# Two residual matrix products per batch element, selected by adapter and condition

A Trainium2 kernel in raw Bass, and a series of changes to it. Each change is traced through the code, then its result is given.

The kernel sorts 64 batch elements by adapter into 16 to 22 tiles of four slots each; the vector and tensor engines build the slot table, the row indices and the `meta` entries. For each tile the GPSIMD queue gathers rows of `x` and `w1`, `stage1` multiplies four chunks of `x` by a block-diagonal matrix holding the condition weights plus identity, and `stage2` multiplies the result by the adapter weight plus identity. The scalar engine rounds each `u` and weight into a high part and the vector engine subtracts to get the low part, so `stage2` sums three products per chunk in PSUM. The scalar engine copies the finished tile to `z_tile`, and the GPSIMD queue scatters it to `out`. The five engine programs run independently, ordered only by counted semaphores; the first tile is handled in two halves, with its last two chunks of `u` in `u_last_ps`.

## The reference

~~~python
import numpy as np
import jax
import jax.numpy as jnp
def _softmax(x, axis=-1):
    return jax.nn.softmax(x, axis=axis)
def _gelu(x):
    return jax.nn.gelu(x, approximate=True)
def _silu(x):
    return jax.nn.silu(x)
def _sigmoid(x):
    return jax.nn.sigmoid(x)
def _layernorm(x, axis=-1, eps=1e-05):
    m = jnp.mean(x, axis=axis, keepdims=True)
    v = jnp.var(x, axis=axis, keepdims=True)
    return (x - m) / jnp.sqrt(v + eps)
def _scatter_add(tgt, idx, src, axis=0):
    return tgt.at[idx].add(src)
def _segment_sum(src, seg, n):
    return jax.ops.segment_sum(src, seg, n)
kernel_name = 'mk_cond_resid_d2_seqx_r8_4d8286'
def setup_inputs(seed: int=0):
    np.random.seed(seed)
    _w = jnp.asarray
    def _rec_inputs():
        import jax
        import jax.numpy as jnp
        _rk = jax.random.key(seed)
        x = -0.000125 + 0.9999 * jax.random.normal(jax.random.fold_in(_rk, 1), (64, 32, 512), jnp.float32)
        _lenS = 32 - jax.random.randint(jax.random.fold_in(_rk, 7), (64,), 0, max(1, 32 // 4) + 1, jnp.int32)
        _lenS2 = 32 - jax.random.randint(jax.random.fold_in(_rk, 8), (64,), 0, max(1, 32 // 4) + 1, jnp.int32)
        itok_B_3_7 = jax.random.randint(jax.random.fold_in(_rk, 11), (64,), 3, 8, jnp.int32)
        itok_B_0_15 = jax.random.randint(jax.random.fold_in(_rk, 12), (64,), 0, 16, jnp.int32)
        return (x, itok_B_3_7, itok_B_0_15)
    x, itok_B_3_7, itok_B_0_15 = _rec_inputs()
    def _L0_cond_setup():
        import jax, jax.numpy as jnp
        import numpy as np
        MAX_LORAS, OUT, IN = (8, 512, 512)
        B, S = (4, 256)
        key = jax.random.key(seed)
        k1, k2, k3 = jax.random.split(key, 3)
        x = jax.random.normal(k1, (B, S, IN), dtype=jnp.float32)
        weight = jax.random.normal(k2, (MAX_LORAS, OUT, IN), dtype=jnp.float32) * 0.02
        adapter_ids = jax.random.randint(k3, (B,), 0, MAX_LORAS, dtype=jnp.int32)
        return {'x': x, 'weight': weight, 'adapter_ids': adapter_ids}
    _L0_cond_all = _L0_cond_setup()
    _L0_cond_in = {k: v for k, v in _L0_cond_all.items() if k in ('weight',)}
    del _L0_cond_all
    def _L1_cond_setup():
        import jax, jax.numpy as jnp
        import numpy as np
        B, C, T = (64, 32, 512)
        S, D = (16, 32)
        key = jax.random.key(seed)
        k1, k2, k3 = jax.random.split(key, 3)
        x = jax.random.normal(k1, (B, C, T), dtype=jnp.float32)
        condition = jax.random.randint(k2, (B,), 0, S, dtype=jnp.int64)
        bound = float(np.sqrt(6.0 / C))
        weights = jax.random.uniform(k3, (S, C, D), dtype=jnp.float32, minval=-bound, maxval=bound)
        return {'x': x, 'condition': condition, 'weights': weights}
    _L1_cond_all = _L1_cond_setup()
    _L1_cond_in = {k: v for k, v in _L1_cond_all.items() if k in ('weights',)}
    del _L1_cond_all
    return {'x': x, 'itok_B_3_7': itok_B_3_7, 'itok_B_0_15': itok_B_0_15, 'L0_cond_weight': _L0_cond_in['weight'], 'L1_cond_weights': _L1_cond_in['weights']}
def reference(x, itok_B_3_7, itok_B_0_15, L0_cond_weight, L1_cond_weights):
    import jax
    import jax.numpy as jnp
    def _L0_cond_ref(x, weight, adapter_ids):
        import jax, jax.numpy as jnp
        import numpy as np
        MAX_LORAS, OUT, IN = (8, 512, 512)
        B, S = (4, 256)
        w = weight[adapter_ids]
        return jnp.einsum('bsi,boi->bso', x, w)
    def _L1_cond_ref(x, condition, weights):
        import jax, jax.numpy as jnp
        import numpy as np
        B, C, T = (64, 32, 512)
        S, D = (16, 32)
        W = weights[condition]
        return jnp.einsum('bct,bcd->bdt', x, W)
    x = x + _L0_cond_ref(x, L0_cond_weight, itok_B_3_7)
    x = x + _L1_cond_ref(x, itok_B_0_15, L1_cond_weights)
    return x
_drawn_inputs = setup_inputs
def setup_inputs(seed=0):
    import zlib
    import numpy as np
    out = dict(_drawn_inputs(seed))
    spreads = {}
    factors = {}
    for name, (base, spread) in spreads.items():
        noise = np.random.default_rng([zlib.crc32(name.encode()), seed]).standard_normal(out[name].shape)
        drawn = base * np.exp(spread * noise) if base else spread * noise
        out[name] = jnp.asarray(drawn.astype(out[name].dtype))
    for name, factor in factors.items():
        out[name] = (out[name] * factor).astype(out[name].dtype)
    return out
~~~

## The kernel

This version passes the check below.

~~~python
from contextlib import ExitStack
import concourse.bass as bass
import numpy as np
from concourse import mybir
F32 = mybir.dt.float32
BF16 = mybir.dt.bfloat16
F32R = mybir.dt.float32r
I32 = mybir.dt.int32
U32 = mybir.dt.uint32
ALU = mybir.AluOpType
AX = mybir.AxisListType
P = 128
BATCH, CH, STEPS = 64, 32, 512
ADAPTERS, CONDS = 8, 16
ROWS = BATCH * CH
SLOTS = P // CH
CHUNKS = STEPS // P
MIN_TILES = BATCH // SLOTS
MAX_TILES = (BATCH + ADAPTERS * (SLOTS - 1)) // SLOTS
GROUP = 4
WARM_UP = 16
LOOPS = (MIN_TILES - GROUP) // GROUP
C_SLOT = 0
C_BEFORE = C_SLOT + MAX_TILES * SLOTS
C_XROW = C_BEFORE + BATCH
C_WROW = C_XROW + 1
C_IDENT = C_WROW + 1
C_MASK = C_IDENT + P
C_BLOCK = C_MASK + SLOTS
C_END = C_BLOCK + CH
I_ADAPTER, I_COND, I_ALL = C_IDENT, C_IDENT + 1, C_IDENT + 2
HEAD = I_ALL + BATCH
M_USED = 0
M_N_USED = M_USED + ADAPTERS
M_N_TILES = M_N_USED + 1
M_PLACE = M_N_TILES + 1
M_NEW = M_PLACE + MAX_TILES
M_END = M_NEW + MAX_TILES
def constants():
    c = np.zeros((P, C_END), np.float32)
    row = np.arange(P)
    c[:, C_SLOT:C_BEFORE] = np.arange(MAX_TILES * SLOTS)
    c[:, C_BEFORE:C_XROW] = np.arange(BATCH) < row[:, None]
    c[:, C_XROW] = ROWS + row % CH
    c[:, C_WROW] = row % CH
    c[:, C_IDENT:C_MASK] = np.eye(P)
    c[:, C_MASK:C_BLOCK] = row[:, None] // CH == np.arange(SLOTS)
    c[:, C_BLOCK:C_END] = row[:, None] % CH == np.arange(CH)
    return c
def build(nc, x, head, w0, w1, const, out):
    with ExitStack() as ctx:
        def sb(name, shape, dt=F32):
            return ctx.enter_context(nc.sbuf_tensor(name, shape, dt))
        def sem(name):
            return ctx.enter_context(nc.semaphore(name))
        w_raw = sb("w_raw", [P, GROUP, CHUNKS * STEPS])
        w_hi = sb("w_hi", [P, ADAPTERS, CHUNKS * STEPS], F32R)
        w_lo = sb("w_lo", [P, ADAPTERS, CHUNKS * STEPS], F32R)
        x_tile = sb("x_tile", [P, GROUP, STEPS])
        w1_rows = sb("w1_rows", [P, GROUP, CH])
        w1_eye = sb("w1_eye", [P, 2, CH])
        block = sb("block", [P, 2, P])
        u_hi = sb("u_hi", [P, 2, CHUNKS * P], F32R)
        u_lo = sb("u_lo", [P, 2, CHUNKS * P], F32R)
        z_tile = sb("z_tile", [P, 2, STEPS])
        head_sb = sb("head_sb", [P, HEAD], I32)
        const_sb = sb("const_sb", [P, C_END - C_IDENT])
        ones = sb("ones", [BATCH, P], BF16)
        zeros = sb("zeros", [P, STEPS], BF16)
        ones_row = sb("ones_row", [P, ADAPTERS])
        onehot = sb("onehot", [BATCH, ADAPTERS], BF16)
        below = sb("below", [BATCH, ADAPTERS])
        same_before = sb("same_before", [BATCH, BATCH])
        rank = sb("rank", [BATCH, 1])
        batch_at = sb("batch_at", [BATCH, SLOTS, P], BF16)
        cond_at = sb("cond_at", [BATCH, SLOTS, P], BF16)
        tiles = sb("tiles", [P, ADAPTERS], I32)
        tiles_end = sb("tiles_end", [1, ADAPTERS])
        present = sb("present", [1, ADAPTERS])
        places_end = sb("places_end", [1, ADAPTERS])
        named = sb("named", [1, ADAPTERS])
        at_place = sb("at_place", [1, ADAPTERS, ADAPTERS])
        base_terms = sb("base_terms", [BATCH, ADAPTERS])
        base = sb("base", [BATCH, 1])
        in_slot = sb("in_slot", [BATCH, MAX_TILES * SLOTS], BF16)
        x_index = sb("x_index", [P, MAX_TILES], U32)
        w1_index = sb("w1_index", [P, MAX_TILES], U32)
        last_tile = sb("last_tile", [1, 1])
        act_dummy = sb("act_dummy", [1, 1])
        tile_no = sb("tile_no", [1, MAX_TILES])
        ended = sb("ended", [1, MAX_TILES, ADAPTERS])
        later_place = sb("later_place", [1, MAX_TILES])
        meta = sb("meta", [1, M_END], I32)
        counts_ps = ctx.enter_context(nc.psum_tensor("counts_ps", [P, ADAPTERS], F32))
        batch_ps = ctx.enter_context(nc.psum_tensor("batch_ps", [P, MAX_TILES], F32))
        cond_ps = ctx.enter_context(nc.psum_tensor("cond_ps", [P, MAX_TILES], F32))
        u_last_ps = ctx.enter_context(nc.psum_tensor("u_last_ps", [P, CHUNKS // 2 * P], F32))
        u_ps = [ctx.enter_context(nc.psum_tensor(f"u_ps{i}", [P, CHUNKS * P], F32)) for i in range(2)]
        z_ps = [ctx.enter_context(nc.psum_tensor(f"z_ps{i}", [P, STEPS], F32)) for i in range(2)]
        head_landed = sem("head_landed")
        rest_landed = sem("rest_landed")
        chunk_landed = [sem(f"chunk_landed{i}") for i in range(CHUNKS)]
        weight_landed = [sem(f"weight_landed{i}") for i in range(ADAPTERS)]
        weights_in = sem("weights_in")
        x_landed = [sem(f"x_landed{i}") for i in range(GROUP)]
        w1_landed = [sem(f"w1_landed{i}") for i in range(GROUP)]
        rows_asked = sem("rows_asked")
        rows_zeroed = sem("rows_zeroed")
        table_step = sem("table_step")
        zeros_set = sem("zeros_set")
        onehot_ready = sem("onehot_ready")
        counts_ready = sem("counts_ready")
        in_slot_ready = sem("in_slot_ready")
        batch_ready = sem("batch_ready")
        cond_ready = sem("cond_ready")
        zeroed = sem("zeroed")
        cond_zeroed = sem("cond_zeroed")
        batch_at_ready = sem("batch_at_ready")
        cond_at_ready = sem("cond_at_ready")
        used_ready = sem("used_ready")
        index_ready = sem("index_ready")
        meta_ready = sem("meta_ready")
        eye_added = sem("eye_added")
        w_hi_ready = sem("w_hi_ready")
        w_split = sem("w_split")
        w1_eye_ready = sem("w1_eye_ready")
        block_ready = sem("block_ready")
        u_ready = sem("u_ready")
        u_hi_ready = sem("u_hi_ready")
        u_split = sem("u_split")
        u_half_ready = sem("u_half_ready")
        u_hi_half_ready = sem("u_hi_half_ready")
        u_half_split = sem("u_half_split")
        z_ready = sem("z_ready")
        z_copied = sem("z_copied")
        z_stored = [sem(f"z_stored{i}") for i in range(2)]
        def const_of(start, width, rows=P):
            if start < C_IDENT:
                return head_sb[0:rows, start:start + width].bitcast(F32)
            return const_sb[0:rows, start - C_IDENT:start - C_IDENT + width]
        def id_of(start, width=1):
            return head_sb[0:BATCH, start:start + width]
        def entry(eng, at, largest, least=0):
            return eng.value_load(meta[0:1, at:at + 1] if isinstance(at, int) else meta[0:1, bass.ds(at, 1)],
                                  min_val=least, max_val=largest)
        def chunk_of(parts, k, c):
            at = slice(c * STEPS, (c + 1) * STEPS)
            return parts[:, k, at] if isinstance(k, int) else parts[:, bass.ds(k, 1), at].squeeze(1)
        def chunk_count(k, c):
            return k * CHUNKS + (c + 1)
        def first_for(eng, g, r):
            return entry(eng, M_NEW + GROUP * g + r, ADAPTERS - 1)
        first_half, last_half = slice(0, CHUNKS // 2 * P), slice(CHUNKS // 2 * P, CHUNKS * P)
        def slot_rows(at):
            rows = at[:].rearrange("b j (i c) -> b (j i) c", c=CH)
            return rows[:, 0:SLOTS * SLOTS:SLOTS + 1, :]
        def known(g, r, least):
            return not isinstance(g, int) or GROUP * g + r >= least
        def pair_uses(g, r):
            return 2 * g + r // 2
        prog = ctx.enter_context(nc.Block())
        @prog.sync
        def _(sp):
            sp.dma_start(head_sb[:], head).then_inc(head_landed, 16)
            sp.dma_start(const_sb[:], const).then_inc(rest_landed, 16)
            sp.wait_ge(used_ready, 1)
            which = entry(sp, M_USED, ADAPTERS - 1)
            for c in range(CHUNKS):
                sp.dma_start(chunk_of(w_raw, 0, c),
                             w0[bass.ds(which, 1), :, c * STEPS:(c + 1) * STEPS].rearrange("a p n -> p (a n)")
                             ).then_inc(chunk_landed[c], 16)
            sp.wait_ge(meta_ready, 1)
            n_used = entry(sp, M_N_USED, ADAPTERS, 1)
            def pass_on(k):
                sp.wait_ge(weight_landed[k], 32)
                sp.sem_inc(weights_in, 1)
            def load_from(k):
                with sp.If(n_used > k):
                    if k >= GROUP:
                        sp.wait_ge(w_split, chunk_count(k - GROUP, CHUNKS - 1))
                    which = entry(sp, M_USED + k, ADAPTERS - 1)
                    for h in range(2):
                        if k == 1 or h == 0:
                            sp.wait_ge(rows_asked, 2 + h if k == 1 else k + 2)
                        half = slice(h * CHUNKS // 2 * STEPS, (h + 1) * CHUNKS // 2 * STEPS)
                        sp.dma_start(w_raw[:, k % GROUP, half],
                                     w0[bass.ds(which, 1), :, half].rearrange("a p n -> p (a n)")
                                     ).then_inc(weight_landed[k], 16)
                    if k > 1:
                        pass_on(k - 1)
                    if k + 1 < ADAPTERS:
                        load_from(k + 1)
                    else:
                        pass_on(k)
                if k > 1:
                    with sp.Else():
                        pass_on(k - 1)
            load_from(1)
        @prog.gpsimd
        def _(pool):
            nc.gpsimd.memset(batch_at[:], 0.0).then_inc(zeroed, 1)
            nc.gpsimd.memset(ones[:], 1.0)
            pool.wait_ge(zeroed, 1)
            nc.gpsimd.iota(slot_rows(batch_at), pattern=[[0, SLOTS], [0, CH]], base=-BATCH,
                           channel_multiplier=1,
                           allow_small_or_imprecise_dtypes=True).then_inc(batch_at_ready, 1)
            nc.gpsimd.memset(x_tile[:], 0.0).then_inc(rows_zeroed, 1)
            pool.wait_ge(rows_zeroed, 1)
            def gather_x(t):
                if t >= GROUP:
                    pool.wait_ge(u_ready, t - GROUP + 1)
                nc.gpsimd.indirect_dma_start(
                    x_tile[:, t % GROUP, :], None, x,
                    bass.IndirectOffsetOnAxis(ap=x_index[:, t:t + 1], axis=0),
                    bounds_check=ROWS - 1, oob_is_err=False,
                    engine_sem=rows_asked).then_inc(x_landed[t % GROUP], 16)
            def gather_w1(t):
                if t >= GROUP:
                    pool.wait_ge(w1_eye_ready, t - GROUP + 1)
                nc.gpsimd.indirect_dma_start(
                    w1_rows[:, t % GROUP, :], None, w1,
                    bass.IndirectOffsetOnAxis(ap=w1_index[:, t:t + 1], axis=0),
                    bounds_check=CONDS * CH - 1, oob_is_err=False).then_inc(w1_landed[t % GROUP], 16)
            def scatter(t):
                pool.wait_ge(z_copied, t + 1)
                nc.gpsimd.indirect_dma_start(
                    out, bass.IndirectOffsetOnAxis(ap=x_index[:, t:t + 1], axis=0),
                    z_tile[:, t % 2, :], None,
                    bounds_check=ROWS - 1, oob_is_err=False).then_inc(z_stored[t % 2], 16)
            def step(t):
                gather_w1(t + GROUP)
                gather_x(t + GROUP)
                if t >= 1:
                    scatter(t - 1)
            def from_tile(t):
                def finish():
                    for last in range(t - 1, t + GROUP):
                        scatter(last)
                    for parity in range(2):
                        pool.wait_ge(z_stored[parity], 16 * ((t + GROUP + 1 - parity) // 2))
                if t + GROUP == MAX_TILES:
                    finish()
                    return
                with pool.If(n_tiles > t + GROUP):
                    step(t)
                    from_tile(t + 1)
                with pool.Else():
                    finish()
            pool.wait_ge(index_ready, 1)
            gather_w1(0)
            pool.wait_ge(index_ready, 2)
            gather_x(0)
            for t in range(1, GROUP):
                gather_w1(t)
                gather_x(t)
            for t in range(MIN_TILES - GROUP):
                step(t)
            pool.wait_ge(meta_ready, 1)
            n_tiles = entry(pool, M_N_TILES, MAX_TILES, MIN_TILES)
            from_tile(MIN_TILES - GROUP)
        @prog.scalar
        def _(act):
            act.wait_ge(zeros_set, 1)
            nc.scalar.copy(act_dummy[:], zeros[0:1, 0:1])
            act.wait_ge(cond_zeroed, 1)
            act.wait_ge(head_landed, 16)
            nc.scalar.copy(slot_rows(cond_at),
                           id_of(I_COND).unsqueeze(2).broadcast_to([BATCH, SLOTS, CH])).then_inc(cond_at_ready, 1)
            def chunk_hi(k, c):
                nc.scalar.copy(chunk_of(w_hi, k, c), chunk_of(w_raw, k % GROUP, c)).then_inc(w_hi_ready, 1)
            def hi_of(k):
                with act.If(k > 0):
                    act.wait_ge(eye_added, k + CHUNKS)
                    for c in range(CHUNKS):
                        chunk_hi(k, c)
            def u_high(g, r):
                act.wait_ge(u_ready, GROUP * g + r + 1)
                nc.scalar.copy(u_hi[:, r % 2, :], u_ps[r % 2][:]).then_inc(u_hi_ready, 1)
            def z_out(g, r):
                act.wait_ge(z_ready, GROUP * g + r + 1)
                if known(g, r, 2):
                    act.wait_ge(z_stored[r % 2], 16 * pair_uses(g, r))
                nc.scalar.copy(z_tile[:, r % 2, :], z_ps[r % 2][:]).then_inc(z_copied, 1)
            def step(g, r, k=None):
                more = not isinstance(g, int) or r + 2 < MAX_TILES
                if more and k is None:
                    k = first_for(act, g, r + 2)
                if known(g, r, 1):
                    z_out(g, r - 1)
                u_high(g, r + 1)
                if more:
                    hi_of(k)
            def from_tile(t):
                def finish():
                    z_out(0, t - 1)
                    z_out(0, t)
                if t + 1 == MAX_TILES:
                    finish()
                    return
                with act.If(n_tiles > t + 1):
                    step(0, t)
                    from_tile(t + 1)
                with act.Else():
                    finish()
            act.wait_ge(meta_ready, 1)
            k1, k2 = first_for(act, 0, 1), first_for(act, 0, 2)
            for c in range(CHUNKS):
                if c == CHUNKS - 1:
                    act.wait_ge(u_half_ready, 1)
                    nc.scalar.copy(u_hi[:, 0, first_half], u_ps[0][:, first_half]).then_inc(u_hi_half_ready, 1)
                    act.wait_ge(u_ready, 1)
                    nc.scalar.copy(u_hi[:, 0, last_half], u_last_ps[:]).then_inc(u_hi_ready, 1)
                act.wait_ge(eye_added, c + 1)
                chunk_hi(0, c)
            hi_of(k1)
            step(0, 0, k2)
            for r in range(1, GROUP):
                step(0, r)
            n_tiles = entry(act, M_N_TILES, MAX_TILES, MIN_TILES)
            with act.Fori(1, LOOPS) as g:
                for r in range(GROUP):
                    step(g, r)
            for t in range(GROUP * LOOPS, MIN_TILES - 1):
                step(0, t)
            from_tile(MIN_TILES - 1)
        @prog.vector
        def _(dve):
            marked = [0]
            def mark(ins):
                marked[0] += 1
                ins.then_inc(table_step, 1)
                return marked[0]
            def after(step):
                dve.wait_ge(table_step, step)
            v = nc.vector
            v.memset(zeros[:], 0.0).then_inc(zeros_set, 1)
            v.memset(cond_at[:], 0.0).then_inc(cond_zeroed, 1)
            ones_set = mark(v.memset(ones_row[:], 1.0))
            dve.wait_ge(head_landed, 16)
            adapter_no = const_of(C_SLOT, ADAPTERS, BATCH)
            v.tensor_scalar(onehot[:], adapter_no, id_of(I_ADAPTER), None, ALU.is_equal).then_inc(onehot_ready, 1)
            mark(v.tensor_scalar(below[:], adapter_no, id_of(I_ADAPTER), None, ALU.is_lt))
            ranked = mark(v.scalar_tensor_tensor(same_before[:], id_of(I_ALL, BATCH), id_of(I_ADAPTER),
                                                 const_of(C_BEFORE, BATCH, BATCH), ALU.is_equal, ALU.mult,
                                                 accum_out=rank[:]))
            dve.wait_ge(counts_ready, 1)
            tiled = mark(v.tensor_scalar(tiles[:], counts_ps[:], 1.0 / SLOTS, 0.5 - 0.5 / SLOTS,
                                         ALU.mult, ALU.add))
            seen = mark(v.tensor_scalar(present[:], counts_ps[0:1, :], 0.0, None, ALU.is_gt))
            after(tiled)
            based = mark(v.scalar_tensor_tensor(base_terms[:], tiles[0:BATCH, :], float(SLOTS), below[:],
                                                ALU.mult, ALU.mult, accum_out=base[:]))
            after(seen)
            placed = mark(v.tensor_tensor_scan(places_end[:], ones_row[0:1, :], present[:], 0.0,
                                               ALU.mult, ALU.add))
            after(based)
            v.tensor_scalar(in_slot[:], const_of(C_SLOT, MAX_TILES * SLOTS, BATCH), rank[:], base[:],
                            ALU.subtract, ALU.is_equal).then_inc(in_slot_ready, 1)
            naming = mark(v.tensor_tensor(named[:], present[:], const_of(C_SLOT, ADAPTERS, 1), ALU.mult))
            sq = [1, ADAPTERS, ADAPTERS]
            after(placed)
            matched = mark(v.tensor_tensor(at_place[:],
                                           const_of(C_SLOT + 1, ADAPTERS, 1).unsqueeze(2).broadcast_to(sq),
                                           places_end[:].unsqueeze(1).broadcast_to(sq), ALU.is_equal))
            tiled_to = mark(v.tensor_tensor_scan(tiles_end[:], ones_row[0:1, :], tiles[0:1, :], 0.0,
                                                 ALU.mult, ALU.add))
            after(matched)
            matched = mark(v.tensor_tensor(at_place[:], at_place[:],
                                           named[:].unsqueeze(1).broadcast_to(sq), ALU.mult))
            dve.wait_ge(cond_ready, 1)
            v.tensor_scalar(w1_index[:], cond_ps[:], float(CH), const_of(C_WROW, 1), ALU.mult,
                            ALU.add).then_inc(index_ready, 1)
            dve.wait_ge(batch_ready, 1)
            v.tensor_scalar(x_index[:], batch_ps[:], float(CH), const_of(C_XROW, 1), ALU.mult,
                            ALU.add).then_inc(index_ready, 1)
            after(matched)
            with nc.allow_low_precision(reason="small whole numbers"):
                v.tensor_reduce(meta[:, M_USED:M_USED + ADAPTERS], at_place[:], AX.X,
                                ALU.add).then_inc(used_ready, 1)
            after(tiled_to)
            lasting = mark(v.tensor_scalar(last_tile[:], tiles_end[:, ADAPTERS - 1:ADAPTERS], -1.0, None,
                                           ALU.add))
            mark(v.tensor_copy(meta[:, M_N_TILES:M_N_TILES + 1], tiles_end[:, ADAPTERS - 1:ADAPTERS]))
            mark(v.tensor_copy(meta[:, M_N_USED:M_N_USED + 1], places_end[:, ADAPTERS - 1:ADAPTERS]))
            after(lasting)
            after(mark(v.tensor_scalar(tile_no[:], const_of(C_SLOT, MAX_TILES, 1), last_tile[:], None, ALU.min)))
            wide = [1, MAX_TILES, ADAPTERS]
            after(mark(v.tensor_tensor(ended[:], tiles_end[:].unsqueeze(1).broadcast_to(wide),
                                       tile_no[:].unsqueeze(2).broadcast_to(wide), ALU.is_le)))
            after(mark(v.tensor_tensor(ended[:], ended[:], present[:].unsqueeze(1).broadcast_to(wide),
                                       ALU.mult)))
            with nc.allow_low_precision(reason="small whole numbers"):
                counted = mark(v.tensor_reduce(meta[:, M_PLACE:M_PLACE + MAX_TILES], ended[:], AX.X, ALU.add))
            after(counted)
            place, new = (slice(m + 1, m + MAX_TILES) for m in (M_PLACE, M_NEW))
            after(mark(v.tensor_tensor(later_place[:, 1:], meta[:, place],
                                       meta[:, M_PLACE:M_PLACE + MAX_TILES - 1], ALU.is_gt)))
            v.tensor_tensor(meta[:, new], meta[:, place], later_place[:, 1:], ALU.mult).then_inc(meta_ready, 1)
            def add_eye(k, chunks=range(CHUNKS)):
                whole = w_raw[:, k, :] if isinstance(k, int) else w_raw[:, bass.ds(k % GROUP, 1), :].squeeze(1)
                blocks = whole.rearrange("p (m c) -> p m c", c=P)
                diag = blocks[:, chunks.start * (CHUNKS + 1):(chunks.stop - 1) * (CHUNKS + 1) + 1:CHUNKS + 1, :]
                v.tensor_tensor(diag, diag, const_of(C_IDENT, P).unsqueeze(1).broadcast_to([P, len(chunks), P]),
                                ALU.add).then_inc(eye_added, 1)
            def chunk_lo(k, c):
                dve.wait_ge(w_hi_ready, chunk_count(k, c))
                v.tensor_tensor(chunk_of(w_lo, k, c), chunk_of(w_raw, k % GROUP, c),
                                chunk_of(w_hi, k, c).bitcast(F32), ALU.subtract).then_inc(w_split, 1)
            def eye_of(k):
                with dve.If(k > 0):
                    dve.wait_ge(weights_in, k)
                    add_eye(k)
            def lo_of(k):
                with dve.If(k > 0):
                    for c in range(CHUNKS):
                        chunk_lo(k, c)
            def diagonal(g, r):
                t, buf = GROUP * g + r, r % GROUP
                dve.wait_ge(w1_landed[buf], 16 * (g + r // GROUP + 1))
                v.tensor_tensor(w1_eye[:, r % 2, :], w1_rows[:, buf, :], const_of(C_BLOCK, CH),
                                ALU.add).then_inc(w1_eye_ready, 1)
                dve.wait_ge(w1_eye_ready, t + 1)
                if known(g, r, 2):
                    dve.wait_ge(u_ready, t - 1)
                shape = [P, SLOTS, CH]
                v.tensor_tensor(block[:, r % 2, :].rearrange("p (j d) -> p j d", d=CH),
                                w1_eye[:, r % 2, :].unsqueeze(1).broadcast_to(shape),
                                const_of(C_MASK, SLOTS).unsqueeze(2).broadcast_to(shape),
                                ALU.mult).then_inc(block_ready, 1)
            def u_low(g, r):
                t = GROUP * g + r
                dve.wait_ge(u_hi_ready, t + 1)
                if known(g, r, 2):
                    dve.wait_ge(z_ready, t - 1)
                v.tensor_tensor(u_lo[:, r % 2, :], u_ps[r % 2][:], u_hi[:, r % 2, :].bitcast(F32),
                                ALU.subtract).then_inc(u_split, 1)
            def step(g, r, k2=None, k3=None):
                if k2 is None:
                    k2, k3 = first_for(dve, g, r + 2), first_for(dve, g, r + 3)
                u_low(g, r + 1)
                diagonal(g, r + 3)
                if isinstance(g, int) and GROUP * g + r == 0:
                    eye_of(k2)
                lo_of(k2)
                eye_of(k3)
            def from_tile(t):
                k2 = first_for(dve, 0, t + 2)
                def finish():
                    lo_of(k2)
                    with dve.If(n_tiles > t + 2):
                        u_low(0, t + 2)
                u_low(0, t + 1)
                if t + 3 == MAX_TILES:
                    finish()
                    return
                with dve.If(n_tiles > t + 3):
                    diagonal(0, t + 3)
                    lo_of(k2)
                    eye_of(first_for(dve, 0, t + 3))
                    from_tile(t + 1)
                with dve.Else():
                    finish()
            dve.wait_ge(meta_ready, 1)
            k1, k2, k3 = (first_for(dve, 0, t) for t in (1, 2, 3))
            dve.wait_ge(rest_landed, 16)
            for c in range(CHUNKS):
                dve.wait_ge(chunk_landed[c], 16)
                add_eye(0, range(c, c + 1))
                if c == 1:
                    diagonal(0, 0)
                if 1 <= c < CHUNKS - 1:
                    chunk_lo(0, c - 1)
            for half, whole, high, split in ((first_half, u_ps[0][:, first_half], u_hi_half_ready, u_half_split),
                                             (last_half, u_last_ps[:], u_hi_ready, u_split)):
                dve.wait_ge(high, 1)
                v.tensor_tensor(u_lo[:, 0, half], whole, u_hi[:, 0, half].bitcast(F32),
                                ALU.subtract).then_inc(split, 1)
            diagonal(0, 1)
            chunk_lo(0, CHUNKS - 2)
            chunk_lo(0, CHUNKS - 1)
            diagonal(0, 2)
            eye_of(k1)
            lo_of(k1)
            step(0, 0, k2, k3)
            for r in range(1, GROUP):
                step(0, r)
            n_tiles = entry(dve, M_N_TILES, MAX_TILES, MIN_TILES)
            with dve.Fori(1, LOOPS) as g:
                for r in range(GROUP):
                    step(g, r)
            for t in range(GROUP * LOOPS, MIN_TILES - 3):
                step(0, t)
            from_tile(MIN_TILES - 3)
        @prog.tensor
        def _(pe):
            pe.wait_ge(batch_at_ready, 1)
            pe.wait_ge(onehot_ready, 1)
            nc.tensor.matmul(counts_ps[:], ones[:], onehot[:]).then_inc(counts_ready, 1)
            pe.wait_ge(in_slot_ready, 1)
            slot_of = in_slot[:].rearrange("b (t j) -> b j t", j=SLOTS)
            def in_rows(result, values, ready):
                for j in range(SLOTS):
                    last = nc.tensor.matmul(result[:], values[:, j, :], slot_of[:, j, :],
                                            start=(j == 0), stop=(j == SLOTS - 1))
                last.then_inc(ready, 1)
            pe.wait_ge(cond_at_ready, 1)
            in_rows(cond_ps, cond_at, cond_ready)
            in_rows(batch_ps, batch_at, batch_ready)
            pe.wait_ge(zeros_set, 1)
            for _ in range(WARM_UP):
                nc.tensor.matmul(z_ps[0][:], zeros[:, 0:P], zeros[:])
            def stage1(g, r):
                t, buf = GROUP * g + r, r % GROUP
                pe.wait_ge(x_landed[buf], 16 * (g + r // GROUP + 1))
                pe.wait_ge(block_ready, t + 1)
                if known(g, r, 2):
                    pe.wait_ge(u_split, t - 1)
                for c in range(CHUNKS):
                    result = u_ps[r % 2][:, c * P:(c + 1) * P]
                    first = isinstance(g, int) and t == 0
                    if first and c >= CHUNKS // 2:
                        result = u_last_ps[:, (c - CHUNKS // 2) * P:(c - CHUNKS // 2 + 1) * P]
                    last = nc.tensor.matmul(result, x_tile[:, buf, c * P:(c + 1) * P], block[:, r % 2, :])
                    if first and c == CHUNKS // 2 - 1:
                        last.then_inc(u_half_ready, 1)
                last.then_inc(u_ready, 1)
            def stage2(g, r):
                t = GROUP * g + r
                first = isinstance(g, int) and t == 0
                if not first:
                    place = entry(pe, M_PLACE + t, ADAPTERS - 1)
                if first:
                    pe.wait_ge(u_hi_half_ready, 1)
                else:
                    pe.wait_ge(u_split, t + 1)
                    pe.wait_ge(w_split, chunk_count(place, CHUNKS - 1))
                if known(g, r, 2):
                    pe.wait_ge(z_copied, t - 1)
                for c in range(CHUNKS):
                    if first:
                        pe.wait_ge(w_split, c + 1)
                    if first and c == CHUNKS // 2:
                        stage1(0, 1)
                        pe.wait_ge(u_split, 1)
                    for n, (u, w) in enumerate(((u_hi, w_hi), (u_hi, w_lo), (u_lo, w_hi))):
                        at = slice(c * STEPS, (c + 1) * STEPS)
                        if first and c == 0 and u is u_lo:
                            pe.wait_ge(u_half_split, 1)
                        last = nc.tensor.matmul(z_ps[r % 2][:], u[:, r % 2, c * P:(c + 1) * P],
                                                w[:, 0, at] if first else w[:, bass.ds(place, 1), at],
                                                start=(c == 0 and n == 0), stop=(c == CHUNKS - 1 and n == 2))
                last.then_inc(z_ready, 1)
            def step(g, r):
                stage1(g, r + 1)
                stage2(g, r)
            def from_tile(t):
                if t + 1 == MAX_TILES:
                    stage2(0, t)
                    return
                with pe.If(n_tiles > t + 1):
                    step(0, t)
                    from_tile(t + 1)
                with pe.Else():
                    stage2(0, t)
            stage1(0, 0)
            stage2(0, 0)
            pe.wait_ge(meta_ready, 1)
            n_tiles = entry(pe, M_N_TILES, MAX_TILES, MIN_TILES)
            for r in range(1, GROUP):
                step(0, r)
            with pe.Fori(1, LOOPS) as g:
                for r in range(GROUP):
                    step(g, r)
            for t in range(GROUP * LOOPS, MIN_TILES - 1):
                step(0, t)
            from_tile(MIN_TILES - 1)
def kernel(x, itok_B_3_7, itok_B_0_15, L0_cond_weight, L1_cond_weights):
    import concourse.bacc as bacc
    from concourse.bass_utils import run_bass_kernel_spmd
    x = np.ascontiguousarray(x)
    id0, id1 = np.asarray(itok_B_3_7), np.asarray(itok_B_0_15)
    const = constants()
    head = np.zeros((P, HEAD), np.int32)
    head[:, :C_IDENT] = const[:, :C_IDENT].view(np.int32)
    head[:BATCH, I_ADAPTER], head[:BATCH, I_COND], head[:BATCH, I_ALL:] = id0, id1, id0
    w0 = np.asarray(L0_cond_weight).transpose(0, 2, 1).reshape(ADAPTERS, CHUNKS, P, STEPS).transpose(0, 2, 1, 3)
    arrays = {
        "x": x.reshape(ROWS, STEPS),
        "head": head,
        "w0": np.ascontiguousarray(w0).reshape(ADAPTERS, P, CHUNKS * STEPS),
        "w1": np.ascontiguousarray(np.asarray(L1_cond_weights).reshape(CONDS * CH, CH)),
        "const": np.ascontiguousarray(const[:, C_IDENT:]),
    }
    nc = bacc.Bacc("TRN2", target_bir_lowering=False, num_devices=1)
    args = {n: nc.dram_tensor(n, a.shape, mybir.dt.from_np(a.dtype), kind="ExternalInput").ap()
            for n, a in arrays.items()}
    out = nc.dram_tensor("out", (ROWS, STEPS), F32, kind="ExternalOutput").ap()
    build(nc, out=out, **args)
    done = run_bass_kernel_spmd(nc, [arrays], core_ids=[0])
    return done.results[0]["out"].reshape(BATCH, CH, STEPS)
~~~

## The check

Each version is built for the chip and then run in the instruction-level simulator with its race detector on. The run must end, and the outputs must be finite and agree with the reference within bounds. A version can fail by a data race (a PSUM bank conflict among them), a semaphore race, a deadlock, NaN or inf, wrong values, a read of memory that it has not written, or a refusal by the build. The simulator fills memory that was never written with NaN and refuses most reads of bytes that still belong to an earlier tile.

## Change 1, to the kernel above

~~~diff
--- before.py
+++ after.py
@@ -516,12 +516,9 @@
                 if known(g, r, 2):
                     pe.wait_ge(u_split, t - 1)
                 for c in range(CHUNKS):
-                    result = u_ps[r % 2][:, c * P:(c + 1) * P]
-                    first = isinstance(g, int) and t == 0
-                    if first and c >= CHUNKS // 2:
-                        result = u_last_ps[:, (c - CHUNKS // 2) * P:(c - CHUNKS // 2 + 1) * P]
-                    last = nc.tensor.matmul(result, x_tile[:, buf, c * P:(c + 1) * P], block[:, r % 2, :])
-                    if first and c == CHUNKS // 2 - 1:
+                    last = nc.tensor.matmul(u_ps[r % 2][:, c * P:(c + 1) * P],
+                                            x_tile[:, buf, c * P:(c + 1) * P], block[:, r % 2, :])
+                    if isinstance(g, int) and t == 0 and c == CHUNKS // 2 - 1:
                         last.then_inc(u_half_ready, 1)
                 last.then_inc(u_ready, 1)
             def stage2(g, r):
~~~

For the first tile, `stage1` now writes all four chunk products into `u_ps[0]` instead of placing the last two in `u_last_ps`. Two things are to be checked: whether `u_last_ps` holds tile 0's products when the scalar and vector engines read it, and whether the scalar copy released by `u_half_ready` is kept apart from the tensor engine's writes to the bank of `u_ps[0]`.

The only writers of `u_last_ps` were the matmuls that took `result = u_last_ps[...]`, and the diff deletes them. For `t = 0` all four matmuls now fill columns 0:512 of `u_ps[0]`, and the fourth raises `u_ready` to 1. The scalar engine passes `act.wait_ge(u_ready, 1)` and runs `nc.scalar.copy(u_hi[:, 0, last_half], u_last_ps[:])`, which reads 256 columns that no instruction has written. The vector engine's subtraction from `u_last_ps[:]` waits on `u_hi_ready`, raised by that copy, so the copy is the first reader.

`u_ps[0]` holds 512 fp32 per partition, 2 KiB, one bank. The matmul for `c = 1` raises `u_half_ready`, and the tensor engine goes on to `c = 2` and `c = 3` in that bank without waiting for the scalar copy. The Trainium skill's PSUM page makes such an overlap a collision error, so this is a second fault. It shares no byte, columns 0:256 against 256:512. The read of `u_last_ps` fails in every order.

Verdict: it reads memory that it has not written, or goes out of bounds.

Result: the version read memory that it had not written, or went out of bounds.

~~~text
RuntimeError: Attempt to read data for psum tensor u_last_ps (id: 4) accessed memory that's uninitialized
~~~

## Change 2, to the kernel above

~~~diff
--- before.py
+++ after.py
@@ -94,7 +94,6 @@
         counts_ps = ctx.enter_context(nc.psum_tensor("counts_ps", [P, ADAPTERS], F32))
         batch_ps = ctx.enter_context(nc.psum_tensor("batch_ps", [P, MAX_TILES], F32))
         cond_ps = ctx.enter_context(nc.psum_tensor("cond_ps", [P, MAX_TILES], F32))
-        u_last_ps = ctx.enter_context(nc.psum_tensor("u_last_ps", [P, CHUNKS // 2 * P], F32))
         u_ps = [ctx.enter_context(nc.psum_tensor(f"u_ps{i}", [P, CHUNKS * P], F32)) for i in range(2)]
         z_ps = [ctx.enter_context(nc.psum_tensor(f"z_ps{i}", [P, STEPS], F32)) for i in range(2)]
         head_landed = sem("head_landed")
@@ -128,9 +127,6 @@
         u_ready = sem("u_ready")
         u_hi_ready = sem("u_hi_ready")
         u_split = sem("u_split")
-        u_half_ready = sem("u_half_ready")
-        u_hi_half_ready = sem("u_hi_half_ready")
-        u_half_split = sem("u_half_split")
         z_ready = sem("z_ready")
         z_copied = sem("z_copied")
         z_stored = [sem(f"z_stored{i}") for i in range(2)]
@@ -150,7 +146,6 @@
             return k * CHUNKS + (c + 1)
         def first_for(eng, g, r):
             return entry(eng, M_NEW + GROUP * g + r, ADAPTERS - 1)
-        first_half, last_half = slice(0, CHUNKS // 2 * P), slice(CHUNKS // 2 * P, CHUNKS * P)
         def slot_rows(at):
             rows = at[:].rearrange("b j (i c) -> b (j i) c", c=CH)
             return rows[:, 0:SLOTS * SLOTS:SLOTS + 1, :]
@@ -303,13 +298,11 @@
                 with act.Else():
                     finish()
             act.wait_ge(meta_ready, 1)
+            n_tiles = entry(act, M_N_TILES, MAX_TILES, MIN_TILES)
             k1, k2 = first_for(act, 0, 1), first_for(act, 0, 2)
             for c in range(CHUNKS):
                 if c == CHUNKS - 1:
-                    act.wait_ge(u_half_ready, 1)
-                    nc.scalar.copy(u_hi[:, 0, first_half], u_ps[0][:, first_half]).then_inc(u_hi_half_ready, 1)
-                    act.wait_ge(u_ready, 1)
-                    nc.scalar.copy(u_hi[:, 0, last_half], u_last_ps[:]).then_inc(u_hi_ready, 1)
+                    u_high(0, 0)
                 act.wait_ge(eye_added, c + 1)
                 chunk_hi(0, c)
             hi_of(k1)
@@ -461,6 +454,7 @@
                 with dve.Else():
                     finish()
             dve.wait_ge(meta_ready, 1)
+            n_tiles = entry(dve, M_N_TILES, MAX_TILES, MIN_TILES)
             k1, k2, k3 = (first_for(dve, 0, t) for t in (1, 2, 3))
             dve.wait_ge(rest_landed, 16)
             for c in range(CHUNKS):
@@ -468,15 +462,10 @@
                 add_eye(0, range(c, c + 1))
                 if c == 1:
                     diagonal(0, 0)
-                if 1 <= c < CHUNKS - 1:
+                if c >= 1:
                     chunk_lo(0, c - 1)
-            for half, whole, high, split in ((first_half, u_ps[0][:, first_half], u_hi_half_ready, u_half_split),
-                                             (last_half, u_last_ps[:], u_hi_ready, u_split)):
-                dve.wait_ge(high, 1)
-                v.tensor_tensor(u_lo[:, 0, half], whole, u_hi[:, 0, half].bitcast(F32),
-                                ALU.subtract).then_inc(split, 1)
+            u_low(0, 0)
             diagonal(0, 1)
-            chunk_lo(0, CHUNKS - 2)
             chunk_lo(0, CHUNKS - 1)
             diagonal(0, 2)
             eye_of(k1)
@@ -484,7 +473,6 @@
             step(0, 0, k2, k3)
             for r in range(1, GROUP):
                 step(0, r)
-            n_tiles = entry(dve, M_N_TILES, MAX_TILES, MIN_TILES)
             with dve.Fori(1, LOOPS) as g:
                 for r in range(GROUP):
                     step(g, r)
@@ -516,13 +504,8 @@
                 if known(g, r, 2):
                     pe.wait_ge(u_split, t - 1)
                 for c in range(CHUNKS):
-                    result = u_ps[r % 2][:, c * P:(c + 1) * P]
-                    first = isinstance(g, int) and t == 0
-                    if first and c >= CHUNKS // 2:
-                        result = u_last_ps[:, (c - CHUNKS // 2) * P:(c - CHUNKS // 2 + 1) * P]
-                    last = nc.tensor.matmul(result, x_tile[:, buf, c * P:(c + 1) * P], block[:, r % 2, :])
-                    if first and c == CHUNKS // 2 - 1:
-                        last.then_inc(u_half_ready, 1)
+                    last = nc.tensor.matmul(u_ps[r % 2][:, c * P:(c + 1) * P],
+                                            x_tile[:, buf, c * P:(c + 1) * P], block[:, r % 2, :])
                 last.then_inc(u_ready, 1)
             def stage2(g, r):
                 t = GROUP * g + r
@@ -530,7 +513,7 @@
                 if not first:
                     place = entry(pe, M_PLACE + t, ADAPTERS - 1)
                 if first:
-                    pe.wait_ge(u_hi_half_ready, 1)
+                    pe.wait_ge(u_hi_ready, 1)
                 else:
                     pe.wait_ge(u_split, t + 1)
                     pe.wait_ge(w_split, chunk_count(place, CHUNKS - 1))
@@ -541,11 +524,10 @@
                         pe.wait_ge(w_split, c + 1)
                     if first and c == CHUNKS // 2:
                         stage1(0, 1)
-                        pe.wait_ge(u_split, 1)
                     for n, (u, w) in enumerate(((u_hi, w_hi), (u_hi, w_lo), (u_lo, w_hi))):
                         at = slice(c * STEPS, (c + 1) * STEPS)
                         if first and c == 0 and u is u_lo:
-                            pe.wait_ge(u_half_split, 1)
+                            pe.wait_ge(u_split, 1)
                         last = nc.tensor.matmul(z_ps[r % 2][:], u[:, r % 2, c * P:(c + 1) * P],
                                                 w[:, 0, at] if first else w[:, bass.ds(place, 1), at],
                                                 start=(c == 0 and n == 0), stop=(c == CHUNKS - 1 and n == 2))
~~~

The change handles the first tile's `u` whole through `u_high(0, 0)` and `u_low(0, 0)`, drops `u_last_ps` and the half semaphores, and loads `n_tiles` earlier. Two things are to be checked: whether the waits around `chunk_lo(0, c - 1)`, `u_high(0, 0)` and `u_low(0, 0)` can all be met in program order, and whether `u_hi_ready` and `u_split` cover every first-tile read in `stage2`.

`chunk_lo(0, c - 1)` waits for `w_hi_ready` at `c`, so the loop asks for 1, 2 and 3. The scalar engine supplies these from `chunk_hi` of chunks 0 to 2, which need `eye_added` at 1 to 3, each raised one trip before. Only then does it stop in `u_high(0, 0)` for `u_ready` at 1. `stage1(0, 0)` raises that after `x_landed[0]` and after `block_ready` at 1, from `diagonal(0, 0)` in trip 1. `u_low(0, 0)` follows on `u_hi_ready`, and `chunk_lo(0, CHUNKS - 1)` on `w_hi_ready` at 4, for which `eye_added` already stands at 4. No wait points forward.

`u_high(0, 0)` writes all 512 columns of `u_hi[:, 0, :]` in one copy, and `u_low(0, 0)` all of `u_lo[:, 0, :]`. `stage2` waits for `u_hi_ready` before its first matmul and for `u_split` before its first `u_lo` matmul; both precede `c = 1` to 3. Chunks 0 to 3 are split once each, in order, so `w_split` at `c + 1` covers chunk `c`. No remaining wait names a removed semaphore.

Verdict: it passes the check.

Result: the version passed the check.

## Change 3, on top of change 2

~~~diff
--- before.py
+++ after.py
@@ -309,7 +309,6 @@
             step(0, 0, k2)
             for r in range(1, GROUP):
                 step(0, r)
-            n_tiles = entry(act, M_N_TILES, MAX_TILES, MIN_TILES)
             with act.Fori(1, LOOPS) as g:
                 for r in range(GROUP):
                     step(g, r)
~~~

The change removes the scalar engine's second load of `n_tiles`, so `from_tile` uses the value loaded right after the `meta_ready` wait. Two things are to be checked: whether the early `n_tiles` value stays intact through the steps and `act.Fori` until `from_tile` compares it, and whether `meta_ready` at 1 implies that `meta` holds its final `M_N_TILES` entry at the early load.

`n_tiles` is loaded by `entry(act, M_N_TILES, MAX_TILES, MIN_TILES)` straight after `act.wait_ge(meta_ready, 1)`, and with the later line gone nothing in the scalar program assigns that name again. The `first_for` calls in `step` return values of their own for `k`, and `act.Fori(1, LOOPS)` binds `g`. `from_tile` takes `n_tiles` from the enclosing function and compares it with `t + 1`, starting at `t = 15`. It thus reads the loaded value itself, between 16 and 22.

`M_N_TILES` is column 9 of `meta`. Its one writer is `mark(v.tensor_copy(meta[:, M_N_TILES:M_N_TILES + 1], ...))`, issued behind `after(tiled_to)`, so `tiles_end` is complete. That copy is the thirteenth mark. The `tile_no` instruction is the fifteenth, and its `after(...)` waits for `table_step` at 15, which needs the copy's increment. The later writes cover columns 10:32 and 33:54, and the last one raises `meta_ready`. Column 9 is therefore final when the scalar engine loads it, and both loads would have returned the same number.

Verdict: it passes the check.

Result: the version passed the check.

## Change 4, to the kernel above

~~~diff
--- before.py
+++ after.py
@@ -530,7 +530,7 @@
                 if not first:
                     place = entry(pe, M_PLACE + t, ADAPTERS - 1)
                 if first:
-                    pe.wait_ge(u_hi_half_ready, 1)
+                    pe.wait_ge(u_hi_ready, 1)
                 else:
                     pe.wait_ge(u_split, t + 1)
                     pe.wait_ge(w_split, chunk_count(place, CHUNKS - 1))
~~~

The tensor engine's first `stage2` now waits on `u_hi_ready` instead of `u_hi_half_ready` before its matmuls. Two things are to be checked: whether the scalar engine can raise `u_hi_ready` without any work the tensor engine issues after this wait, and whether `u_hi_ready` at 1 implies that both `first_half` and `last_half` of `u_hi[:, 0, :]` are written.

The scalar engine raises `u_hi_ready` with its copy from `u_last_ps[:]`. Ahead of that copy it waits for `eye_added` at 1, 2 and 3, `u_half_ready` at 1 and `u_ready` at 1. The last two come from the second and fourth matmuls of `stage1(0, 0)`, which the tensor engine issues before it enters `stage2`. The vector engine raises `eye_added` from landed chunks; between those it waits for `w1_landed[0]` and for `w_hi_ready` at 1 and 2, which the scalar engine gives before it stops for `u_half_ready`. Nothing in this chain needs a matmul behind the new wait.

The two scalar copies write columns 0:256 and then 256:512 of `u_hi[:, 0, :]`, and only the second raises `u_hi_ready`. The Trainium skill's PSUM page gives ScalarE a strict FIFO queue and has an attached increment fire on completion, so a count of 1 covers both halves. `u_hi_half_ready` keeps its waiter in the vector engine's first subtraction, and the waits on `u_half_split` and `u_split` still guard `u_lo`. Every first-tile operand is written when read.

Verdict: it passes the check.

Result: the version passed the check.
